# A change to a kernel

A Trainium2 kernel in raw Bass. Each change is traced through the code before it is run; then its result is given, and at the end why.

## The inputs

From the reference program:

~~~python
kernel_name = 'mk_prb_d1_jaxref_r4_4adf6a'
~~~

The reference program's inputs, by name, type and shape:

~~~text
L0_attn_x: float32 [1, 2048, 512]
L0_attn_x_q: float32 [1, 1, 512]
L0_attn_x_k: float32 [1, 1, 512]
L0_attn_x_v: float32 [1, 1, 512]
L0_attn_Wq: float32 [512, 512]
L0_attn_Wk: float32 [512, 512]
L0_attn_Wv: float32 [512, 512]
L0_attn_emb0: float32 [1, 1, 512]
L0_attn_emb1: float32 [1, 1, 512]
L0_ffn_Wr: float32 [64, 512]
L0_ffn_router_bias: float32 [64]
L0_ffn_affinity: float32 [64, 4]
L0_ffn_te_W1: float32 [256, 512]
L0_ffn_te_b1: float32 [256]
L0_ffn_te_W2: float32 [4, 256]
L0_ffn_te_b2: float32 [4]
L0_ffn_Wg: float32 [64, 512, 128]
L0_ffn_Wu: float32 [64, 512, 128]
L0_ffn_Wd: float32 [64, 128, 512]
L0_ffn_Sg: float32 [2, 512, 512]
L0_ffn_Su: float32 [2, 512, 512]
L0_ffn_Sd: float32 [2, 512, 512]
~~~

## The kernel

This version passes the check below. Parts that the changes do not touch are left out, as marked.

~~~python
from contextlib import ExitStack, contextmanager
import concourse.bass as bass
from concourse import mybir
ALU = mybir.AluOpType
# ... lines 5 to 10 stand in the diff
U32 = mybir.dt.uint32
P = 128
N = 2048
D = 512
DC = D // P
NT = N // P
CH = 512
NCH = N // CH
TPC = CH // P
H = 8
DH = D // H
VW = DH + 1
E = 64
K = 4
F = 128
NS = 8
SLOTS = NT * NS
SCORES_FREE, PROBS_FREE, SUMS_FREE, ROWS_FREE = 2, 4, 2, 2
WCOLS = DC * 2 * F + D
EPS = 1e-5
THRESHOLD = 0.001
ND = 4
assert (K * N + E * (P - 1)) // P <= SLOTS <= P
ROW_E0, ROW_E1, ROW_AFF, ROW_RB, ROW_B2 = 0, D, 2 * D, 2 * D + ND * E, 2 * D + ND * E + E
# ... lines 35 to 37 left out
def at_least(eng, sem, value):
    if not (isinstance(value, int) and value <= 0):
        eng.wait_ge(sem, value)
class Own:
    def __init__(self, eng, sem):
        self.eng, self.sem, self.base, self.n = eng, sem, 0, 0
    def mark(self, ins):
        ins.then_inc(self.sem, 1)
        self.n += 1
    def wait(self):
        self.eng.wait_ge(self.sem, self.base + self.n)
    def step(self, ins):
        self.mark(ins)
        self.wait()
    @contextmanager
    def loop(self, trips, per_trip, first=0):
# ... lines 54 to 59 left out
def slot_steps(step, loop):
    for f in range(NS + 1):
        step(0, f, 0)
    with loop(NT - 2) as i:
        for f in range(1, NS + 1):
            step(i * NS, f, i)
    for f in range(1, NS):
# ... lines 67 to 125 stand in the diff
        ident = sb("ident", [P, P])
        iota_e = sb("iota_e", [P, E])
        iota_s = sb("iota_s", [P, P], F16)
        tok_i = sb("tok_i", [P, NT])
        part_i = sb("part_i", [P, 1])
        before = sb("before", [P, P], BF16)
# ... lines 132 to 152 left out
        eid_row = sb("eid_row", [1, SLOTS], I32)
        slotf = sb("slotf", [P, K, NT])
        sloti = sb("sloti", [P, NT, K], U32)
        hii = sb("hii", [P, K, NT], I32)
        hif = sb("hif", [P, K, NT])
        lof = sb("lof", [P, K, NT])
# ... lines 159 to 168 stand in the diff
        dve_own, act_own, pool_own = sem("dve_own"), sem("act_own"), sem("pool_own")
        consts = sem("consts")
        var_eps, rstd_ok, xn_ok, xn_out = sem("var_eps"), sem("rstd_ok"), sem("xn_ok"), sem("xn_out")
        xT_ps, xT_ok, xm_ok = sem("xT_ps"), sem("xT_ok"), sem("xm_ok")
        lg_ps, h1_ps, h1_ok, h1b_ok, z_ps, z_ok, z_exp = (sem(n) for n in (
            "lg_ps", "h1_ps", "h1_ok", "h1b_ok", "z_ps", "z_ok", "z_exp"))
        lg_shift, lg_exp, onehot_ok, rank_ps, count_ps = (sem(n) for n in (
            "lg_shift", "lg_exp", "onehot_ok", "rank_ps", "count_ps"))
        pair_ok, list_ps, eid_ok, eid_ps, idx_ok, eidrow_ok, route_read = (sem(n) for n in (
# ... lines 178 to 193 stand in the diff
        block = ctx.enter_context(nc.Block())
        chunks = list(range(NCH))[::-1]
        units = [(hh, c) for hh in range(2) for c in chunks]
        pairs = [(v, p) for v, (_, c) in enumerate(units) for p in range(2 * (c + 1))]
        NU, NP = len(units), len(pairs)
        first_pair = [min(n for n, (w, _) in enumerate(pairs) if w == v) for v in range(NU)]
        def last_of(v):
            return first_pair[v] + 2 * (units[v][1] + 1)
# ... lines 202 to 204 left out
        def _(sp):
            xv = x.rearrange("(t p) d -> p t d", p=P)
            for g in range(NCH):
                sp.dma_start(xs[:, g * TPC:(g + 1) * TPC, :], xv[:, g * TPC:(g + 1) * TPC, :]).then_inc(x_in[g], 16)
            sp.dma_start(cols_sb[:, :], cols).then_inc(cols_in, 16)
            sp.dma_start(wr_sb, wr).then_inc(wr_in, 16)
            sp.dma_start(te1_sb, te1).then_inc(te_in, 16)
            sp.dma_start(te2_sb[:, :, :], te2).then_inc(te_in, 16)
            for m in range(3):
                sp.dma_start(wq_sb[:, m], wqkv[m]).then_inc(w_in[m], 16)
            sp.dma_start(rows_sb[:, :], rows.to_broadcast([P, ROW_COLS])).then_inc(rows_in, 16)
            xnv = xn_dram.rearrange("(t p) d -> p t d", p=P)
# ... lines 217 to 257 stand in the diff
                sp.dma_start(ov[:, c * TPC:(c + 1) * TPC, :], acc[:, c * TPC:(c + 1) * TPC, :]).then_inc(fin_out, 16)
            sp.wait_ge(fin_out, 16 * NCH)
        @block.gpsimd
        def _(pool):
            own = Own(pool, pool_own)
            own.mark(pool.memset(ident[:, :], 0.0))
            own.mark(pool.memset(ones_b[:, :], 1.0))
            own.mark(pool.memset(before[:, :], 1.0))
# ... lines 266 to 272 stand in the diff
            own.step(pool.iota(part_i[:, :], [[0, 1]], base=0, channel_multiplier=1, allow_small_or_imprecise_dtypes=True))
            own.step(pool.affine_select(out=ident[:, :], in_=ident[:, :], compare_op=ALU.not_equal, fill=1.0, base=0,
                                        pattern=[[-1, P]], channel_multiplier=1))
            pool.affine_select(out=before[:, :], in_=before[:, :], compare_op=ALU.is_gt, fill=0.0, base=0,
                               pattern=[[1, P]], channel_multiplier=-1).then_inc(consts, 1)
            for g in range(NCH):
# ... lines 279 to 282 left out
            for c in range(NCH):
                pool.wait_ge(xT_ok, (c + 1) * TPC)
                if c:
                    pool.wait_ge(mixed[1], c)
# ... lines 287 to 296 left out
            def gather(s, r):
                own.step(pool.tensor_copy(idx_now[:, r:r + 1], idx[:, bass.ds(s, 1)]))
                pool.nop(nofuse=True)
                pool.indirect_dma_start(out=xg[:, r, :], out_offset=None, in_=xn_dram,
                                        in_offset=bass.IndirectOffsetOnAxis(ap=idx_now[:, r:r + 1], axis=0)).then_inc(
                    xg_in[r], 16)
            pool.wait_ge(xn_out, 16 * NCH)
            pool.wait_ge(idx_ok, 1)
# ... lines 305 to 307 left out
            def step(base, f, i):
                s = base + f
                if f and (not isinstance(s, int) or s + 3 < SLOTS):
                    pool.wait_ge(gt_ps, s)
                    gather(s + 3, (f + 3) % 4)
# ... lines 313 to 318 stand in the diff
                own.step(pool.tensor_copy(idx_now[:, q % 2 * K:q % 2 * K + K], sloti[:, bass.ds(m * -TPC + (NT - TPC + q), 1), :].rearrange("p t k -> p (t k)")))
                pool.nop(nofuse=True)
                for k in range(K):
                    pool.indirect_dma_start(
                        out=yrows[:, q % 2, k, :], out_offset=None, in_=y_dram,
                        in_offset=bass.IndirectOffsetOnAxis(ap=idx_now[:, q % 2 * K + k:q % 2 * K + k + 1], axis=0)).then_inc(
                        yrows_in[q % 2], 16)
            with own.loop(H // 2, TPC) as m:
                for v, (hh, c) in enumerate(units):
                    if v % NCH < 2:
                        gather_rows(m, 2 * hh + v % NCH)
                    for q in range(2):
                        n = first_pair[v] + 2 * c + q
                        pool.wait_ge(p_ok, m * NP + (n + 1 + SCORES_FREE))
# ... lines 333 to 340 left out
        def _(act):
            own = Own(act, act_own)
            for t in range(NT):
                act.wait_ge(xT_ps, t + 1)
                act.activation(xnT[:, :, 1 + t * P:1 + (t + 1) * P], psum[:, t % 2, :].rearrange("p (c n) -> p c n", c=DC),
                               ACT.Copy).then_inc(xT_ok, 1)
            act.wait_ge(h1_ps, 1)
            act.wait_ge(cols_in, 16)
            for j in range(2):
                g = act.activation(h1[:, j:j + 1], psum[:, 6, j:j + 1], ACT.Gelu, bias=cols_sb[:, COL_B1 + j:COL_B1 + j + 1],
                                   scale=1.0 / N)
            g.then_inc(h1_ok, 1)
            def values(c):
# ... lines 354 to 399 stand in the diff
                    o = first_column(units[v][1], p)
                    act.wait_ge(s_ps, m * NP + (n + 1))
                    act.wait_ge(pv_ps, m * NP + (n + 1))
                    act.activation(pr[:, n % 4, :, o:CH], psum[:, 2 * (n % 2):2 * (n % 2) + 2, o:CH], ACT.Exp,
                                   scale=4.0).then_inc(p_ok, 1)
        @block.tensor
        def _(pe):
            pe.wait_ge(consts, 1)
            for t in range(NT):
                pe.wait_ge(xn_ok, t + 1)
                at_least(pe, xT_ok, t - 1)
                for d in range(DC):
                    mm = pe.transpose(psum[:, t % 2, d * P:(d + 1) * P], xs[:, t, d * P:(d + 1) * P], ident[:, :])
                mm.then_inc(xT_ps, 1)
            pe.wait_ge(wr_in, 16)
            pe.wait_ge(xT_ok, NT)
            for t in range(NT):
                for d in range(DC):
                    mm = pe.matmul(psum[:, 4 + t // 8, (t % 8) * E:(t % 8 + 1) * E], xnT[:, d, 1 + t * P:1 + (t + 1) * P],
# ... lines 419 to 422 left out
            for j in range(2):
                for d in range(DC):
                    mm = pe.matmul(psum[:, 6, j:j + 1], te1_sb[:, d, j * P:(j + 1) * P], xm[:, 0, d:d + 1],
                                   start=d == 0, stop=d == DC - 1)
            mm.then_inc(h1_ps, 1)
            def project(c):
                for m in range(3):
                    pe.wait_ge(w_in[m], 16)
                    pe.wait_ge(vmixed if m == 2 else mixed[m], c + 1)
                    for n in range(DC):
# ... lines 433 to 440 left out
                        for d in range(DC):
                            if m < 2:
                                mm = pe.matmul(psum[:, u % 4, :], wq_sb[:, m, d, n * P:(n + 1) * P], mix[:, m, d, :],
                                               start=d == 0, stop=d == DC - 1)
                            else:
                                mm = pe.matmul(psum[:, u % 4, :], mix[:, 2, d, n * P:(n + 1) * P], wq_sb[:, 2, d, :],
# ... lines 447 to 450 left out
            for j in range(2):
                mm = pe.matmul(psum[:, 7, 0:ND], h1b[:, j, :], te2_sb[:, j, :], start=j == 0, stop=j == 1)
# ... lines 453 to 455 left out
            for m, w in ((0, before), (1, ones_b)):
                for b in range(2):
                    for k in range(K):
                        mm = pe.matmul(psum[:, 4 + 2 * m + b, :], w[:, :], oh[:, k, b * 8:(b + 1) * 8, :].rearrange("p t e -> p (t e)"),
                                       start=k == 0, stop=k == K - 1)
                mm.then_inc(count_ps if m else rank_ps, 1)
            project(2)
            for n in range(K * NT):
                pe.wait_ge(pair_ok, n + 1)
                mm = pe.matmul(psum[:, 4, 0:P], list_a[:, n % 4, :], list_b[:, n % 4, :], start=n == 0, stop=n == K * NT - 1)
                mm.then_inc(list_ps, 1)
            pe.wait_ge(eid_ok, 1)
            pe.matmul(psum[0:1, 6, 0:P], eid[:, :], ident[:, :], start=True, stop=True).then_inc(eid_ps, 1)
# ... lines 469 to 526 stand in the diff
                    v, p = pairs[n]
# ... lines 528 to 538 stand in the diff
                    v, p = pairs[n]
                    hh, c = units[v]
                    pe.wait_ge(p_ok, m * NP + (n + 1 + SCORES_FREE))
                    if p >= 2 * c:
# ... lines 543 to 545 left out
                    for j in range(2):
                        o = max(2 * p + j - TPC * c, 0) * P
                        mm = pe.matmul(psum[0:VW, 4 + v % 2, o:CH], vst[:, hh, 2 * p + j, :], pr[:, n % 4, j, o:CH],
                                       start=2 * p + j == 0, stop=2 * p + j == TPC * (c + 1) - 1)
                    mm.then_inc(pv_ps, 1)
                def back(v):
                    pe.wait_ge(oT_ok, m * NU + (v + 1 + SUMS_FREE))
                    pe.wait_ge(o_read, m * NU + (v + 1))
                    for t in range(TPC):
                        mm = pe.transpose(psum[:, 6 + v % 2, t * VW:(t + 1) * VW], osb[:, t * P:(t + 1) * P], ident[0:VW, 0:VW])
# ... lines 556 to 566 left out
        def _(dve):
# ... lines 568 to 586 left out
            dve.tensor_tensor(xm[:, 0, :], xm[:, 0, :], xm[:, 1, :], ALU.add).then_inc(xm_ok, 1)
            def shift_mix(m, c):
                dve.wait_ge(xx_ok, c + 1)
                if c:
                    dve.wait_ge(proj_ps, (c - 1) * 3 * DC + (m + 1) * DC)
                for d in range(DC):
                    ins = dve.scalar_tensor_tensor(mix[:, m, d], xx[:, d], cols_sb[:, m * DC + d:m * DC + d + 1],
                                                   xnT[:, d, c * CH + 1:(c + 1) * CH + 1], ALU.mult, ALU.add)
                ins.then_inc(mixed[m], 1)
            def trigger(m, c):
                for n in range(DC):
                    u = c * 3 * DC + m * DC + n
                    dve.wait_ge(proj_ps, u + 1)
                    own.mark(dve.tensor_scalar(low, psum[:, u % 4, :], THRESHOLD, 0.5, ALU.is_gt, ALU.subtract))
# ... lines 601 to 608 stand in the diff
            dve.wait_ge(h1_ok, 1)
            for j in range(2):
                ins = dve.tensor_copy(h1b[:, j, :], h1[:, j:j + 1].to_broadcast([P, P]))
            ins.then_inc(h1b_ok, 1)
# ... lines 613 to 619 left out
            dve.tensor_scalar(td[:, 8:9], td[:, 10:11], -1.0, None, ALU.mult).then_inc(z_ok, 1)
# ... lines 621 to 642 left out
            for k in range(K):
                ins = dve.tensor_tensor(oh[:, k], iota_e[:, :].unsqueeze(1).to_broadcast([P, NT, E]),
# ... lines 645 to 687 left out
            def pair(n):
# ... lines 689 to 691 left out
                dve.tensor_scalar(list_b[:, n % 4, :], iota_s[:, :], hif[:, k, t:t + 1], tok_i[:, t:t + 1],
                                  ALU.is_equal, ALU.mult).then_inc(pair_ok, 1)
# ... lines 694 to 696 left out
            for n in range(K * NT):
                pair(n)
            dve.wait_ge(list_ps, K * NT)
            dve.tensor_copy(idx[:, :], psum[:, 4, 0:P]).then_inc(idx_ok, 1)
            dve.wait_ge(eid_ps, 1)
# ... lines 702 to 744 stand in the diff
            dve.nop(nofuse=True).then_inc(o_read, SUMS_FREE)
            dve.nop(nofuse=True).then_inc(o_ps, 1)
            dve.nop(nofuse=True).then_inc(combined, ROWS_FREE)
            for c in chunks:
                dve.wait_ge(acc_in[c], 16)
            def combine(m, q):
                tile = m * -TPC + (NT - TPC + q)
                dve.wait_ge(yrows_in[q % 2], m * (16 * K * 2) + 16 * K * (q // 2 + 1))
                dst = acc[:, bass.ds(tile, 1), :].rearrange("p a d -> p (a d)")
                for k in range(K):
                    ins = dve.scalar_tensor_tensor(dst, yrows[:, q % 2, k, :], wgt[:, k, bass.ds(tile, 1)], dst, ALU.mult, ALU.add)
                    if k < K - 1:
                        own.step(ins)
                ins.then_inc(combined, 1)
                dve.wait_ge(combined, m * TPC + (q + 1 + ROWS_FREE))
            with own.loop(H // 2, NU * 2 + TPC * (K - 1)) as m:
                for v, (hh, c) in enumerate(units):
# ... lines 762 to 782 stand in the diff
        dve.tensor_scalar(xs[:, t, :], xs[:, t, :], mv[:, t, 0:1], rstd[:, t:t + 1], ALU.subtract, ALU.mult).then_inc(xn_ok, 1)
def kernel(**inputs):
    import numpy as np
    import concourse.bacc as bacc
# ... lines 787 to 819 left out
~~~

## The check

Each version is built for the chip and then run in the instruction-level simulator with its race detector on. The run must end, and the outputs must be finite and agree with the reference within bounds. A version can fail by a data race, a semaphore race, a deadlock, NaN or inf, wrong values, a read of memory that it has not written, or a refusal by the build. The simulator fills memory that was never written with NaN and refuses most reads of bytes that still belong to an earlier tile.

## Change 1, to the kernel above

~~~diff
--- before.py
+++ after.py
@@ -5,6 +5,7 @@
 ACT = mybir.ActivationFunctionType
 AX_X = mybir.AxisListType.X
 F32 = mybir.dt.float32
+F32R = mybir.dt.float32r
 BF16 = mybir.dt.bfloat16
 F16 = mybir.dt.float16
 I32 = mybir.dt.int32
@@ -67,59 +68,17 @@
         step((NT - 1) * NS, f, NT - 1)
 def build(nc, x, wqkv, cols, rows, wr, te1, te2, wshared, wexperts, out):
     with ExitStack() as ctx:
-        def sb(name, shape, dt=F32):
-            return ctx.enter_context(nc.sbuf_tensor(name, shape, dt))
+        def sb(name, shape, dt=F32, phase=ctx):
+            return phase.enter_context(nc.sbuf_tensor(name, shape, dt))
         def sem(name):
             return ctx.enter_context(nc.semaphore(name))
         xn_dram = nc.dram_tensor("xn_dram", [N, D], F32, kind="Internal").ap()
         part_dram = nc.dram_tensor("part_dram", [NT, P, D], F32, kind="Internal").ap()
         y_dram = nc.dram_tensor("y_dram", [SLOTS * P, D], F32, kind="Internal").ap()
+        q_dram = nc.dram_tensor("q_dram", [D, N], BF16, kind="Internal").ap()
+        k_dram = nc.dram_tensor("k_dram", [D, N], BF16, kind="Internal").ap()
+        v_dram = nc.dram_tensor("v_dram", [H, P, NT, VW], F32, kind="Internal").ap()
         y_slots = y_dram.rearrange("(s p) d -> s p d", p=P)
-        reg_a = sb("reg_a", [P, NS * WCOLS])
-        wq_sb = reg_a[:, 0:3 * DC * D].rearrange("p (m c n) -> p m c n", m=3, c=DC)
-        mix = reg_a[:, 3 * DC * D:6 * DC * D].rearrange("p (m c n) -> p m c n", m=3, c=DC)
-        sw = reg_a[:, :].rearrange("p (u n) -> p u n", u=NS)
-        acc = reg_a[:, 0:NT * D].rearrange("p (t d) -> p t d", t=NT)
-        yrows = reg_a[:, NT * D:NT * D + 2 * K * D].rearrange("p (b k d) -> p b k d", b=2, k=K)
-        reg_b = sb("reg_b", [P, NT * D])
-        xs = reg_b[:, :].rearrange("p (t d) -> p t d", t=NT)
-        lg = reg_b[:, 0:1024].rearrange("p (t e) -> p t e", t=NT)
-        lb = reg_b[:, 1024:2048].rearrange("p (t e) -> p t e", t=NT)
-        ex = reg_b[:, 2048:3072].rearrange("p (t e) -> p t e", t=NT)
-        pos = reg_b[:, 3072:4096].rearrange("p (t e) -> p t e", t=NT)
-        prod = reg_b[:, 4096:5120].rearrange("p (t e) -> p t e", t=NT)
-        oh = reg_b[:, 5120:7168].bitcast(BF16).rearrange("p (k t e) -> p k t e", k=K, t=NT)
-        cum = reg_b[:, 7168:8192].rearrange("p (t e) -> p t e", t=NT)
-        ew = reg_b[:, 0:4 * WCOLS].rearrange("p (r n) -> p r n", r=4)
-        xg = reg_b[:, 4 * WCOLS:4 * WCOLS + 4 * D].rearrange("p (r d) -> p r d", r=4)
-        reg_c = sb("reg_c", [P, 4608])
-        xx = reg_c[:, 0:DC * CH].rearrange("p (c n) -> p c n", c=DC)
-        low = reg_c[:, 2048:2304].bitcast(BF16)
-        high = reg_c[:, 2304:2560].bitcast(BF16)
-        te1_sb = reg_c[:, 2560:3584].rearrange("p (c n) -> p c n", c=DC)
-        wr_sb = reg_c[:, 3584:3840].rearrange("p (c n) -> p c n", c=DC)
-        h1b = reg_c[:, 3840:4096].rearrange("p (j n) -> p j n", j=2)
-        list_a = reg_c[:, 4096:4352].bitcast(F16).rearrange("p (r n) -> p r n", r=4)
-        list_b = reg_c[:, 4352:4608].bitcast(F16).rearrange("p (r n) -> p r n", r=4)
-        xgT = reg_c[:, 0:1024].rearrange("p (b c n) -> p b c n", b=2, c=DC)
-        xst = reg_c[:, 1024:1536].rearrange("p (c n) -> p c n", c=DC)
-        sg = reg_c[:, 1536:1792].rearrange("p (u n) -> p u n", u=2)
-        hb = reg_c[:, 1792:2048].rearrange("p (u n) -> p u n", u=2)
-        hT = reg_c[:, 2048:2304].rearrange("p (u n) -> p u n", u=2)
-        ysb = reg_c[:, 2304:3328].rearrange("p (b n) -> p b n", b=2)
-        psh = reg_c[:, 3328:3840]
-        xt = reg_c[:, 3840:4352]
-        pr = reg_c[:, 0:4096].rearrange("p (r j n) -> p r j n", r=4, j=2)
-        xo = reg_c[:, 4096:4352].rearrange("p (t d) -> p t d", t=TPC)
-        rden = reg_c[:, 4352:4356]
-        XW = N + 8
-        xnT_t = sb("xnT", [P, DC * XW])
-        xnT = xnT_t[:, :].rearrange("p (c n) -> p c n", c=DC)
-        keys = xnT_t[:, 0:N].bitcast(BF16).rearrange("p (h n) -> p h n", h=2)
-        vst = xnT_t[:, N:N + 2 * NT * VW].rearrange("p (h t v) -> p h t v", h=2, t=NT)
-        osb = xnT_t[0:VW, N + 2 * NT * VW:N + 2 * NT * VW + CH]
-        bits = [sb("qbits", [P, DC, N], BF16), sb("kbits", [P, DC, N], BF16)]
-        vals = sb("vals", [P, NT, H * VW])
         rows_sb = sb("rows_sb", [P, ROW_COLS])
         cols_sb = sb("cols_sb", [P, COL_COLS])
         te2_sb = sb("te2_sb", [P, 2, ND])
@@ -159,10 +118,64 @@
         idx = sb("idx", [P, SLOTS], U32)
         idx_now = sb("idx_now", [P, 2 * K], U32)
         psum = ctx.enter_context(nc.psum_tensor("psum", [P, 8, CH], F32))
+        with ExitStack() as front:
+            reg_b = sb("reg_b", [P, NT * D], phase=front)
+            reg_c = sb("reg_c", [P, 4608], phase=front)
+            XW = N + 8
+            xnT = sb("xnT", [P, DC, XW], phase=front)
+            reg_a = sb("reg_a", [P, 6 * DC * D], phase=front)
+            bits = [sb("qbits", [P, DC, N], BF16, front), sb("kbits", [P, DC, N], BF16, front)]
+            vals = sb("vals", [P, H, NT, VW], phase=front)
+        wq_sb = reg_a[:, 0:3 * DC * D].rearrange("p (m c n) -> p m c n", m=3, c=DC)
+        mix = reg_a[:, 3 * DC * D:6 * DC * D].rearrange("p (m c n) -> p m c n", m=3, c=DC)
+        xs = reg_b[:, :].rearrange("p (t d) -> p t d", t=NT)
+        lg = reg_b[:, 0:1024].rearrange("p (t e) -> p t e", t=NT)
+        lb = reg_b[:, 1024:2048].rearrange("p (t e) -> p t e", t=NT)
+        ex = reg_b[:, 2048:3072].rearrange("p (t e) -> p t e", t=NT)
+        pos = reg_b[:, 3072:4096].rearrange("p (t e) -> p t e", t=NT)
+        prod = reg_b[:, 4096:5120].rearrange("p (t e) -> p t e", t=NT)
+        oh = reg_b[:, 5120:7168].bitcast(BF16).rearrange("p (k t e) -> p k t e", k=K, t=NT)
+        cum = reg_b[:, 7168:8192].rearrange("p (t e) -> p t e", t=NT)
+        xx = reg_c[:, 0:DC * CH].rearrange("p (c n) -> p c n", c=DC)
+        te1_sb = reg_c[:, 2560:3584].rearrange("p (c n) -> p c n", c=DC)
+        wr_sb = reg_c[:, 3584:3840].rearrange("p (c n) -> p c n", c=DC)
+        h1b = reg_c[:, 3840:4096].rearrange("p (j n) -> p j n", j=2)
+        list_a = reg_c[:, 2048:2304].bitcast(F16).rearrange("p (r n) -> p r n", r=4)
+        list_b = reg_c[:, 2304:2560].bitcast(F16).rearrange("p (r n) -> p r n", r=4)
+        low, high = reg_c[:, 4096:4352].bitcast(BF16), reg_c[:, 4352:4608].bitcast(BF16)
+        with ExitStack() as middle:
+            sraw = sb("sraw", [P, 2 * WCOLS + 16], phase=middle)
+            eraw = sb("eraw", [P, 4, WCOLS], phase=middle)
+            xg = sb("xg", [P, 4, D], phase=middle)
+            ew_r = [sb(f"ew_r{b}", [P, 2, WCOLS], F32R, middle) for b in range(2)]
+            xT_r = sb("xT_r", [P, 2, 2, DC, P], F32R, middle)
+            xst_r = sb("xst_r", [P, 2, DC, P], F32R, middle)
+            xtile = sb("xtile", [P, D], phase=middle)
+            h_r = sb("h_r", [P, 2, 2, P], F32R, middle)
+            hb = sb("hb", [P, 2, F], phase=middle)
+            sg = sb("sg", [P, 2, F], phase=middle)
+            ysb = sb("ysb", [P, 2, D], phase=middle)
+            psh = sb("psh", [P, D], phase=middle)
+            xt = sb("xt", [P, D], phase=middle)
+            sw_r = sb("sw_r", [P, NS, 2, WCOLS], F32R, middle)
+        with ExitStack() as end:
+            keys = sb("keys", [DH, 2, N], BF16, end)
+            queries = sb("queries", [DH, 2, N], BF16, end)
+            vst = sb("vst", [P, 2, NT, VW], phase=end)
+            osb_t = sb("osb", [VW, CH], phase=end)
+            xo = sb("xo", [P, TPC, DH], phase=end)
+            rden = sb("rden", [P, TPC], phase=end)
+            pr = sb("pr", [P, 4, 2, CH], phase=end)
+            acc = sb("acc", [P, NT, D], phase=end)
+            yrows = sb("yrows", [P, 2, K, D], phase=end)
+        osb = osb_t[:, :]
         def gate_up(w, c):
             return w[:, c * 2 * F:(c + 1) * 2 * F]
         def down(w):
             return w[:, DC * 2 * F:WCOLS]
+        UP, DOWN, ALL = slice(0, DC * 2 * F), slice(DC * 2 * F, WCOLS), slice(0, WCOLS)
+        def as_f32(ap):
+            return ap.bitcast(F32)
         x_in = [sem(f"x_in{g}") for g in range(NCH)]
         rows_in, cols_in, te_in, wr_in = sem("rows_in"), sem("cols_in"), sem("te_in"), sem("wr_in")
         w_in = [sem(f"w_in{m}") for m in range(3)]
@@ -178,16 +191,21 @@
             "pair_ok", "list_ps", "eid_ok", "eid_ps", "idx_ok", "eidrow_ok", "route_read"))
         xx_ok, mixed, vmixed = sem("xx_ok"), [sem("mixed_q"), sem("mixed_k")], sem("vmixed")
         proj_ps, bits_read, v_read = sem("proj_ps"), sem("bits_read"), sem("v_read")
-        sw_in = [sem(f"sw_in{f}") for f in range(NS)]
+        sw_in = [sem(f"sw_in{b}") for b in range(2)]
         ew_in = [sem(f"ew_in{r}") for r in range(4)]
         xg_in = [sem(f"xg_in{r}") for r in range(4)]
-        gt_ps, xgT_ok, stage_ok = sem("gt_ps"), sem("xgT_ok"), sem("stage_ok")
-        gu_ps, silu_ok, h_ok, hT_ps, hT_ok = ([sem(f"{n}_moe"), sem(f"{n}_shared")] for n in (
-            "gu_ps", "silu_ok", "h_ok", "hT_ps", "hT_ok"))
+        bits_ok, bits_out, v_out = sem("bits_ok"), sem("bits_out"), sem("v_out")
+        xtile_in, st_ps, gt_ps = sem("xtile_in"), sem("st_ps"), sem("gt_ps")
+        x_high, x_low, st_high, st_low = sem("x_high"), sem("x_low"), sem("st_high"), sem("st_low")
+        eup_high, eup_low, edn_high, edn_low = sem("eup_high"), sem("eup_low"), sem("edn_high"), sem("edn_low")
+        sw_high, sw_low = sem("sw_high"), sem("sw_low")
+        gu_ps, silu_ok, h_ok, hT_ps, hT_high, hT_low = ([sem(f"{n}_moe"), sem(f"{n}_shared")] for n in (
+            "gu_ps", "silu_ok", "h_ok", "hT_ps", "hT_high", "hT_low"))
         y_ps, y_ok, y_out = sem("y_ps"), sem("y_ok"), [sem("y_out0"), sem("y_out1")]
         sh_ps, part_ok, part_out, xt_in = sem("sh_ps"), sem("part_ok"), sem("part_out"), sem("xt_in")
         sh_read = sem("sh_read")
-        staged, acc_in, combined = sem("staged"), [sem(f"acc_in{c}") for c in range(NCH)], sem("combined")
+        head_in = [sem("head_in0"), sem("head_in1")]
+        acc_in, combined = [sem(f"acc_in{c}") for c in range(NCH)], sem("combined")
         yrows_in = [sem("yrows_in0"), sem("yrows_in1")]
         s_ps, p_ok, masked, pv_ps, oT_ok, o_ps, o_read, unit_ok, fin_out = (sem(n) for n in (
             "s_ps", "p_ok", "masked", "pv_ps", "oT_ok", "o_ps", "o_read", "unit_ok", "fin_out"))
@@ -217,41 +235,82 @@
             for g in range(NCH):
                 sp.wait_ge(xn_ok, (g + 1) * TPC)
                 sp.dma_start(xnv[:, g * TPC:(g + 1) * TPC, :], xs[:, g * TPC:(g + 1) * TPC, :]).then_inc(xn_out, 16)
-            def load_expert(s, slot_in_ring):
+            def load_expert(s, r):
                 e = sp.value_load(eid_row[0:1, bass.ds(s, 1)], min_val=0, max_val=E - 1)
-                sp.dma_start(ew[:, slot_in_ring, :], wexperts[bass.ds(e, 1)].rearrange("a p n -> p (a n)")).then_inc(
-                    ew_in[slot_in_ring], 16)
+                sp.dma_start(eraw[:, r, :], wexperts[bass.ds(e, 1)].rearrange("a p n -> p (a n)")).then_inc(ew_in[r], 16)
+            def load_shared(u):
+                sp.dma_start(sraw[:, u % 2 * WCOLS:(u % 2 + 1) * WCOLS], wshared[u]).then_inc(sw_in[u % 2], 16)
+            def store_chunk(c):
+                t = slice(c * CH, (c + 1) * CH)
+                sp.wait_ge(bits_ok, (c + 1) * 2 * DC)
+                for m, d in ((0, q_dram), (1, k_dram)):
+                    sp.dma_start(d.rearrange("(c p) n -> p c n", p=P)[:, :, t], bits[m][:, :, t]).then_inc(bits_out, 16)
+                sp.wait_ge(v_read, (c + 1) * TPC)
+                sp.wait_ge(consts, 1)
+                sp.dma_start(v_dram.rearrange("h p t v -> p h t v")[:, :, c * TPC:(c + 1) * TPC],
+                             vals[:, :, c * TPC:(c + 1) * TPC]).then_inc(v_out, 16)
+            for c in range(NCH - 1):
+                store_chunk(c)
             sp.wait_ge(eidrow_ok, 1)
             sp.wait_ge(route_read, 1)
+            sp.wait_ge(vmixed, NCH)
             for s in range(4):
                 load_expert(s, s)
+            for u in range(2):
+                load_shared(u)
+            sp.dma_start(xtile[:, :], xn_dram[0:P, :]).then_inc(xtile_in, 16)
+            store_chunk(NCH - 1)
             sp.wait_ge(proj_ps, NCH * 3 * DC)
-            for f in range(NS):
-                sp.dma_start(sw[:, f, :], wshared[f]).then_inc(sw_in[f], 16)
-            sp.dma_start(xt, x[0:P, :]).then_inc(xt_in, 16)
+            sp.dma_start(xt[:, :], x[0:P, :]).then_inc(xt_in, 16)
             def step(base, f, i):
                 s = base + f
                 if f == 0:
                     return
+                if isinstance(s, int) and s < NS - 1:
+                    sp.wait_ge(sw_low, s + 1)
+                    load_shared(s + 1)
                 sp.wait_ge(y_ok, s)
                 sp.dma_start(y_slots[bass.ds(s - 1, 1)].rearrange("a p d -> p (a d)"), ysb[:, (f - 1) % 2, :]).then_inc(
                     y_out[(f - 1) % 2], 16)
                 if not isinstance(s, int) or s + 3 < SLOTS:
+                    sp.wait_ge(edn_low, s)
                     load_expert(s + 3, (f + 3) % 4)
+                if f == 2 and not (isinstance(i, int) and i == NT - 1):
+                    sp.wait_ge(st_ps, i + 1)
+                    sp.dma_start(xtile[:, :], xn_dram[bass.ds((i + 1) * P, P), :]).then_inc(xtile_in, 16)
                 if f == NS:
                     sp.wait_ge(part_ok, i + 1)
-                    sp.dma_start(part_dram[bass.ds(i, 1)].rearrange("a p d -> p (a d)"), psh).then_inc(part_out, 16)
-                    sp.dma_start(xt, x[bass.ds((i + 1) * P, P), :]).then_inc(xt_in, 16)
+                    sp.dma_start(part_dram[bass.ds(i, 1)].rearrange("a p d -> p (a d)"), psh[:, :]).then_inc(part_out, 16)
+                    sp.dma_start(xt[:, :], x[bass.ds((i + 1) * P, P), :]).then_inc(xt_in, 16)
             slot_steps(step, lambda n: sp.Fori(1, 1 + n))
+            sp.wait_ge(edn_low, SLOTS)
+            sp.wait_ge(eup_low, SLOTS)
+            sp.wait_ge(bits_out, 16 * 2 * NCH)
+            sp.wait_ge(v_out, 16 * NCH)
+            def load_head(m, hh):
+                h = m * 2 + hh
+                for dst, d in ((queries, q_dram), (keys, k_dram)):
+                    sp.dma_start(dst[:, hh, :], d.rearrange("(h r) n -> h r n", r=DH)[bass.ds(h, 1)].rearrange(
+                        "a r n -> r (a n)")).then_inc(head_in[hh], 16)
+                sp.dma_start(vst[:, hh].rearrange("p t v -> p (t v)"), v_dram[bass.ds(h, 1)].rearrange(
+                    "a p t v -> p (a t v)")).then_inc(head_in[hh], 16)
+            load_head(0, 0)
+            load_head(0, 1)
             sp.wait_ge(y_ok, SLOTS)
             sp.dma_start(y_slots[SLOTS - 1], ysb[:, (SLOTS - 1) % 2, :]).then_inc(y_out[(SLOTS - 1) % 2], 16)
             sp.wait_ge(part_ok, NT)
-            sp.dma_start(part_dram[NT - 1], psh).then_inc(part_out, 16)
+            sp.dma_start(part_dram[NT - 1], psh[:, :]).then_inc(part_out, 16)
             sp.wait_ge(part_out, 16 * NT)
+            sp.wait_ge(y_out[0], 16 * SLOTS // 2)
+            sp.wait_ge(y_out[1], 16 * SLOTS // 2)
             sp.wait_ge(sh_ps, SLOTS)
             for c in chunks:
                 sp.dma_start(acc[:, c * TPC:(c + 1) * TPC, :],
                              part_dram[c * TPC:(c + 1) * TPC].rearrange("t p d -> p t d")).then_inc(acc_in[c], 16)
+            with sp.Fori(0, H // 2 - 1) as m:
+                for hh in range(2):
+                    sp.wait_ge(pv_ps, m * NP + (last_of(NCH * hh + NCH - 1) + PROBS_FREE))
+                    load_head(m + 1, hh)
             ov = out.rearrange("(t p) d -> p t d", p=P)
             for n, c in enumerate(chunks):
                 sp.wait_ge(unit_ok, (H // 2) * NU - NCH + n + 1)
@@ -266,7 +325,7 @@
             own.mark(pool.memset(mhalf[:, :], -0.5))
             own.mark(pool.memset(xnT[:, :, 0:1], 0.0))
             own.mark(pool.memset(ones_e[:, :], 1.0))
-            own.mark(pool.memset(vals[:, :, :].rearrange("p t (h v) -> p (t h) v", h=H)[:, :, DH:VW], 1.0))
+            own.mark(pool.memset(vals[:, :, :, :].rearrange("p h t v -> p (h t) v")[:, :, DH:VW], 1.0))
             own.mark(pool.iota(iota_e[:, :], [[1, E]], base=0, channel_multiplier=0, allow_small_or_imprecise_dtypes=True))
             own.mark(pool.iota(iota_s[:, :], [[1, P]], base=0, channel_multiplier=0, allow_small_or_imprecise_dtypes=True))
             own.mark(pool.iota(tok_i[:, :], [[P, NT]], base=0, channel_multiplier=1, allow_small_or_imprecise_dtypes=True))
@@ -313,6 +372,7 @@
             slot_steps(step, lambda n: own.loop(n, NS, 1))
             pool.wait_ge(y_out[0], 16 * SLOTS // 2)
             pool.wait_ge(y_out[1], 16 * SLOTS // 2)
+            pool.wait_ge(part_out, 16 * NT)
             pool.wait_ge(sh_ps, SLOTS)
             def gather_rows(m, q):
                 pool.wait_ge(combined, m * TPC + (q - 1 + ROWS_FREE))
@@ -354,46 +414,81 @@
                 for t in range(TPC):
                     u = c * 3 * DC + 2 * DC + t
                     act.wait_ge(proj_ps, u + 1)
-                    act.activation(vals[:, c * TPC + t, :].rearrange("p (h v) -> p h v", h=H)[:, :, 0:DH],
+                    act.activation(vals[:, :, c * TPC + t, 0:DH],
                                    psum[:, u % 4, :].rearrange("p (h v) -> p h v", h=H), ACT.Sigmoid).then_inc(v_read, 1)
             values(0)
             act.wait_ge(z_ok, 1)
             act.activation(td[:, 4:8], td[:, 0:4], ACT.Exp, bias=td[:, 8:9], accum_out=td[:, 9:10]).then_inc(z_exp, 1)
             act.wait_ge(lg_shift, 1)
             act.activation(ex, ex, ACT.Exp).then_inc(lg_exp, 1)
-            for c in range(1, NCH):
+            for c in range(1, NCH - 1):
                 values(c)
-            def tokens(s, f):
+            def expert_high(s, f, cols, done, used):
+                act.wait_ge(ew_in[f % 4], 16 * (s // 4 + 1) if isinstance(s, int) else (s - f % 4) * 4 + 16)
+                at_least(act, used, s - 1)
+                act.activation(ew_r[f % 2][:, 0, cols], eraw[:, f % 4, cols], ACT.Copy).then_inc(done, 1)
+            def shared_high(u):
+                act.wait_ge(sw_in[u % 2], 16 * (u // 2 + 1))
+                if u == 2:
+                    act.wait_ge(bits_out, 16 * 2 * NCH)
+                    act.wait_ge(v_out, 16 * NCH)
+                act.activation(sw_r[:, u, 0], sraw[:, u % 2 * WCOLS:(u % 2 + 1) * WCOLS], ACT.Copy).then_inc(sw_high, 1)
+            def tokens_high(s, f):
                 act.wait_ge(gt_ps, s + 1)
                 at_least(act, gu_ps[0], s - 1)
-                act.activation(xgT[:, f % 2], psum[:, 0, :].rearrange("p (c n) -> p c n", c=DC), ACT.Copy).then_inc(xgT_ok, 1)
-            def stage(i):
-                act.activation(xst, xnT[:, :, bass.ds(i * P + 1, P)], ACT.Copy).then_inc(stage_ok, 1)
+                act.activation(xT_r[:, f % 2, 0], psum[:, 0, :].rearrange("p (c n) -> p c n", c=DC), ACT.Copy).then_inc(x_high, 1)
+            def tile_high(i):
+                act.wait_ge(st_ps, i + 1)
+                act.activation(xst_r[:, 0], psum[:, 0, :].rearrange("p (c n) -> p c n", c=DC), ACT.Copy).then_inc(st_high, 1)
             def silu(kind, s):
                 act.wait_ge(gu_ps[kind], s + 1)
                 at_least(act, h_ok[kind], s)
                 act.activation(sg[:, kind], psum[:, 1 + kind, 0:F], ACT.Silu).then_inc(silu_ok[kind], 1)
+            def hidden_high(kind, s):
+                act.wait_ge(hT_ps[kind], s + 1)
+                at_least(act, y_ps if kind == 0 else sh_ps, s)
+                act.activation(h_r[:, kind, 0], psum[:, 3 + kind, 0:P], ACT.Copy).then_inc(hT_high[kind], 1)
             def rows_out(y, f):
                 act.wait_ge(y_ps, y + 1)
                 at_least(act, y_out[f % 2], 16 * (y // 2) if isinstance(y, int) else (y - f % 2) * 8)
                 act.activation(ysb[:, f % 2], psum[:, 5 + f % 2, :], ACT.Copy).then_inc(y_ok, 1)
-            stage(0)
-            tokens(0, 0)
+            act.wait_ge(bits_ok, NCH * 2 * DC)
+            act.wait_ge(idx_ok, 1)
+            act.wait_ge(mixed[1], NCH)
+            act.wait_ge(vmixed, NCH)
+            expert_high(0, 0, UP, eup_high, gu_ps[0])
+            expert_high(0, 0, DOWN, edn_high, y_ps)
+            values(NCH - 1)
+            act.wait_ge(proj_ps, NCH * 3 * DC)
+            shared_high(0)
+            tile_high(0)
+            tokens_high(0, 0)
             def step(base, f, i):
                 s = base + f
+                more = not isinstance(s, int) or s + 1 < SLOTS
+                if more:
+                    expert_high(s + 1, f + 1, UP, eup_high, gu_ps[0])
                 silu(0, s)
                 if f:
+                    hidden_high(1, s - 1)
+                if more:
+                    tokens_high(s + 1, f + 1)
+                if f:
                     rows_out(s - 1, f - 1)
-                if not isinstance(s, int) or s + 1 < SLOTS:
-                    tokens(s + 1, f + 1)
+                if more:
+                    expert_high(s + 1, f + 1, DOWN, edn_high, y_ps)
+                if isinstance(s, int) and s + 1 < NS:
+                    shared_high(s + 1)
                 silu(1, s)
-                if f == NS - 1 and not (isinstance(i, int) and i == NT - 1):
-                    stage(i + 1)
+                hidden_high(0, s)
+                if f == NS - 1 and more:
+                    tile_high(i + 1)
             slot_steps(step, lambda n: act.Fori(1, 1 + n))
+            hidden_high(1, SLOTS - 1)
             rows_out(SLOTS - 1, SLOTS - 1)
-            act.wait_ge(y_out[0], 16 * SLOTS // 2)
-            act.wait_ge(y_out[1], 16 * SLOTS // 2)
-            act.wait_ge(part_out, 16 * NT)
+            act.wait_ge(edn_low, SLOTS)
+            act.wait_ge(eup_low, SLOTS)
+            act.wait_ge(gt_ps, SLOTS)
             act.nop(nofuse=True).then_inc(p_ok, SCORES_FREE)
             with act.Fori(0, H // 2) as m:
                 for n, (v, p) in enumerate(pairs):
@@ -469,58 +564,81 @@
             project(3)
             def transpose_tokens(s, f):
                 pe.wait_ge(xg_in[f % 4], 16 * (s // 4 + 1) if isinstance(s, int) else (s - f % 4) * 4 + 16)
-                at_least(pe, xgT_ok, s)
+                at_least(pe, x_low, s)
                 for d in range(DC):
                     mm = pe.transpose(psum[:, 0, d * P:(d + 1) * P], xg[:, f % 4, d * P:(d + 1) * P], ident[:, :])
                 mm.then_inc(gt_ps, 1)
+            def transpose_tile(i, slots):
+                pe.wait_ge(xtile_in, i * 16 + 16)
+                at_least(pe, x_low, slots)
+                for d in range(DC):
+                    mm = pe.transpose(psum[:, 0, d * P:(d + 1) * P], xtile[:, d * P:(d + 1) * P], ident[:, :])
+                mm.then_inc(st_ps, 1)
+            def in_parts(dst, lhs, rhs, first, last):
+                for n, (a, b) in enumerate(((1, 0), (0, 1), (0, 0))):
+                    mm = pe.matmul(dst, lhs[a], rhs[b], start=first and n == 0, stop=last and n == 2)
+                return mm
             def up(kind, s, lhs, w):
                 at_least(pe, h_ok[kind], s)
                 for d in range(DC):
-                    mm = pe.matmul(psum[:, 1 + kind, 0:2 * F], lhs[:, d, :], gate_up(w, d), start=d == 0, stop=d == DC - 1)
+                    mm = in_parts(psum[:, 1 + kind, 0:2 * F], [lhs[:, a, d, :] for a in range(2)],
+                                  [gate_up(w[:, b], d) for b in range(2)], d == 0, d == DC - 1)
                 mm.then_inc(gu_ps[kind], 1)
             def transpose_hidden(kind, s):
                 pe.wait_ge(h_ok[kind], s + 1)
-                at_least(pe, hT_ok[kind], s)
+                at_least(pe, hT_low[kind], s)
                 pe.transpose(psum[:, 3 + kind, 0:P], hb[:, kind, :], ident[:, :]).then_inc(hT_ps[kind], 1)
             def down_expert(y, f):
-                pe.wait_ge(hT_ok[0], y + 1)
+                pe.wait_ge(edn_low, y + 1)
+                pe.wait_ge(hT_low[0], y + 1)
                 at_least(pe, y_ok, y - 1)
-                pe.matmul(psum[:, 5 + f % 2, :], hT[:, 0, :], down(ew[:, f % 4]), start=True, stop=True).then_inc(y_ps, 1)
+                w = ew_r[f % 2]
+                in_parts(psum[:, 5 + f % 2, :], [h_r[:, 0, a, :] for a in range(2)], [down(w[:, b]) for b in range(2)],
+                         True, True).then_inc(y_ps, 1)
             def down_shared(y, f, tile):
-                pe.wait_ge(hT_ok[1], y + 1)
+                pe.wait_ge(hT_low[1], y + 1)
                 u = f % NS
                 if u == 0:
                     at_least(pe, sh_read, tile)
-                pe.matmul(psum[:, 7, :], hT[:, 1, :], down(sw[:, u]), start=u == 0, stop=u == NS - 1).then_inc(sh_ps, 1)
+                in_parts(psum[:, 7, :], [h_r[:, 1, a, :] for a in range(2)], [down(sw_r[:, u, b]) for b in range(2)],
+                         u == 0, u == NS - 1).then_inc(sh_ps, 1)
             pe.wait_ge(idx_ok, 1)
             pe.wait_ge(eidrow_ok, 1)
             pe.wait_ge(bits_read, NCH * 2 * DC)
             pe.wait_ge(v_read, NT)
+            transpose_tile(0, 0)
+            pe.wait_ge(st_low, 1)
             transpose_tokens(0, 0)
             def step(base, f, i):
                 s = base + f
-                pe.wait_ge(xgT_ok, s + 1)
-                pe.wait_ge(ew_in[f % 4], 16 * (s // 4 + 1) if isinstance(s, int) else (s - f % 4) * 4 + 16)
-                up(0, s, xgT[:, f % 2], ew[:, f % 4])
+                pe.wait_ge(x_low, s + 1)
+                pe.wait_ge(eup_low, s + 1)
+                up(0, s, xT_r[:, f % 2], ew_r[f % 2])
                 if f:
                     down_expert(s - 1, f - 1)
                     transpose_hidden(1, s - 1)
-                if not isinstance(s, int) or s + 1 < SLOTS:
-                    transpose_tokens(s + 1, f + 1)
                 u = f % NS
                 tile = i if f < NS else i + 1
                 if u == 0:
-                    pe.wait_ge(stage_ok, tile + 1)
-                pe.wait_ge(sw_in[u], 16)
-                up(1, s, xst, sw[:, u])
+                    pe.wait_ge(st_low, tile + 1)
+                if not isinstance(s, int) or s + 1 < SLOTS:
+                    transpose_tokens(s + 1, f + 1)
+                if isinstance(s, int) and s < NS:
+                    pe.wait_ge(sw_low, s + 1)
+                up(1, s, xst_r, sw_r[:, u])
                 if f:
                     down_shared(s - 1, f - 1, i)
                 transpose_hidden(0, s)
+                if f == NS - 1 and (not isinstance(s, int) or s + 1 < SLOTS):
+                    transpose_tile(i + 1, s + 2)
             slot_steps(step, lambda n: pe.Fori(1, 1 + n))
             down_expert(SLOTS - 1, SLOTS - 1)
             transpose_hidden(1, SLOTS - 1)
             down_shared(SLOTS - 1, SLOTS - 1, NT - 1)
-            pe.wait_ge(xgT_ok, SLOTS)
+            pe.wait_ge(x_low, SLOTS)
+            pe.wait_ge(h_ok[0], SLOTS)
+            pe.wait_ge(h_ok[1], SLOTS)
+            pe.wait_ge(hT_low[0], SLOTS)
             pe.nop(nofuse=True).then_inc(pv_ps, PROBS_FREE)
             with pe.Fori(0, H // 2) as m:
                 def scores(n):
@@ -528,11 +646,11 @@
                     hh, c = units[v]
                     o = first_column(c, p)
                     if n == first_pair[v] and v % NCH == 0:
-                        pe.wait_ge(staged, m * 2 + (hh + 1))
+                        pe.wait_ge(head_in[hh], m * 48 + 48)
                     pe.wait_ge(p_ok, m * NP + (n + 1))
                     for j in range(2):
                         mm = pe.matmul(psum[:, 2 * (n % 2) + j, o:CH], keys[:, hh, (2 * p + j) * P:(2 * p + j + 1) * P],
-                                       bits[0][:, :, c * CH + o:(c + 1) * CH][:, bass.ds(m, 1), :].rearrange("p a n -> p (a n)"),
+                                       queries[:, hh, c * CH + o:(c + 1) * CH],
                                        start=True, stop=True)
                     mm.then_inc(s_ps, 1)
                 def weighted(n):
@@ -601,8 +719,9 @@
                     dve.tensor_scalar(high, psum[:, u % 4, :], -THRESHOLD, 0.5, ALU.is_ge, ALU.subtract).then_inc(bits_read, 1)
                     dve.wait_ge(bits_read, c * 2 * DC + m * DC + n + 1)
                     own.wait()
-                    own.step(dve.tensor_tensor_scan(bits[m][:, n, c * CH:(c + 1) * CH], high, low,
-                                                    bits[m][:, n, c * CH - 1:c * CH] if c else -0.5, ALU.min, ALU.max))
+                    dve.tensor_tensor_scan(bits[m][:, n, c * CH:(c + 1) * CH], high, low,
+                                           bits[m][:, n, c * CH - 1:c * CH] if c else -0.5, ALU.min, ALU.max).then_inc(bits_ok, 1)
+                    dve.wait_ge(bits_ok, c * 2 * DC + m * DC + n + 1)
             dve.wait_ge(cols_in, 16)
             shift_mix(0, 0)
             shift_mix(1, 0)
@@ -702,43 +821,64 @@
             dve.tensor_copy(eid_row[:, :], psum[0:1, 6, 0:P]).then_inc(eidrow_ok, 1)
             for m in range(2):
                 trigger(m, 3)
+            def expert_low(s, f, cols, high, done):
+                dve.wait_ge(high, s + 1)
+                dve.tensor_tensor(ew_r[f % 2][:, 1, cols], eraw[:, f % 4, cols], as_f32(ew_r[f % 2][:, 0, cols]),
+                                  ALU.subtract).then_inc(done, 1)
+            def shared_low(u):
+                dve.wait_ge(sw_high, u + 1)
+                dve.tensor_tensor(sw_r[:, u, 1], sraw[:, u % 2 * WCOLS:(u % 2 + 1) * WCOLS], as_f32(sw_r[:, u, 0]),
+                                  ALU.subtract).then_inc(sw_low, 1)
+            def tokens_low(s, f):
+                dve.wait_ge(x_high, s + 1)
+                dve.tensor_tensor(xT_r[:, f % 2, 1], psum[:, 0, :].rearrange("p (c n) -> p c n", c=DC),
+                                  as_f32(xT_r[:, f % 2, 0]), ALU.subtract).then_inc(x_low, 1)
+            def tile_low(i):
+                dve.wait_ge(st_high, i + 1)
+                dve.tensor_tensor(xst_r[:, 1], psum[:, 0, :].rearrange("p (c n) -> p c n", c=DC), as_f32(xst_r[:, 0]),
+                                  ALU.subtract).then_inc(st_low, 1)
             def hidden(kind, s):
                 dve.wait_ge(silu_ok[kind], s + 1)
                 at_least(dve, hT_ps[kind], s)
                 dve.tensor_tensor(hb[:, kind], psum[:, 1 + kind, F:2 * F], sg[:, kind], ALU.mult).then_inc(h_ok[kind], 1)
-            def hidden_T(kind, s):
-                dve.wait_ge(hT_ps[kind], s + 1)
-                at_least(dve, y_ps if kind == 0 else sh_ps, s)
-                dve.tensor_copy(hT[:, kind], psum[:, 3 + kind, 0:P]).then_inc(hT_ok[kind], 1)
+            def hidden_low(kind, s):
+                dve.wait_ge(hT_high[kind], s + 1)
+                dve.tensor_tensor(h_r[:, kind, 1], psum[:, 3 + kind, 0:P], as_f32(h_r[:, kind, 0]),
+                                  ALU.subtract).then_inc(hT_low[kind], 1)
             def shared_out(i):
                 dve.wait_ge(sh_ps, (i + 1) * NS)
                 dve.wait_ge(xt_in, 16 * (i + 1))
                 at_least(dve, part_out, 16 * i)
-                dve.tensor_tensor(psh, psum[:, 7, :], xt, ALU.add).then_inc(sh_read, 1)
+                dve.tensor_tensor(psh[:, :], psum[:, 7, :], xt[:, :], ALU.add).then_inc(sh_read, 1)
                 dve.wait_ge(sh_read, i + 1)
-                dve.tensor_tensor(psh, psh, rows_sb[:, ROW_E0:ROW_E0 + D], ALU.add).then_inc(part_ok, 1)
+                dve.tensor_tensor(psh[:, :], psh[:, :], rows_sb[:, ROW_E0:ROW_E0 + D], ALU.add).then_inc(part_ok, 1)
+            expert_low(0, 0, UP, eup_high, eup_low)
+            expert_low(0, 0, DOWN, edn_high, edn_low)
+            shared_low(0)
+            tile_low(0)
+            tokens_low(0, 0)
             def step(base, f, i):
                 s = base + f
+                more = not isinstance(s, int) or s + 1 < SLOTS
+                if more:
+                    expert_low(s + 1, f + 1, UP, eup_high, eup_low)
                 hidden(0, s)
                 if f:
-                    hidden_T(1, s - 1)
+                    hidden_low(1, s - 1)
+                if more:
+                    tokens_low(s + 1, f + 1)
+                    expert_low(s + 1, f + 1, DOWN, edn_high, edn_low)
+                if isinstance(s, int) and s + 1 < NS:
+                    shared_low(s + 1)
                 hidden(1, s)
                 if f == NS:
                     shared_out(i)
-                hidden_T(0, s)
+                hidden_low(0, s)
+                if f == NS - 1 and more:
+                    tile_low(i + 1)
             slot_steps(step, lambda n: dve.Fori(1, 1 + n))
-            hidden_T(1, SLOTS - 1)
+            hidden_low(1, SLOTS - 1)
             shared_out(NT - 1)
-            dve.wait_ge(gu_ps[1], SLOTS)
-            dve.wait_ge(stage_ok, NT)
-            for hh in range(2):
-                dve.memset(keys[DH - DH * hh:2 * DH - DH * hh, hh, :].bitcast(U32), 0)
-            def stage(m, hh):
-                rows_ = slice(DH * hh, DH * hh + DH)
-                dve.tensor_copy(keys[rows_, hh, :], bits[1][rows_, bass.ds(m, 1), :].rearrange("p a n -> p (a n)"))
-                dve.tensor_copy(vst[:, hh], vals[:, :, bass.ds(m * (2 * VW) + hh * VW, VW)]).then_inc(staged, 1)
-            stage(0, 0)
-            stage(0, 1)
             own.step(dve.tensor_tensor(rows_sb[:, ROW_E1:ROW_E1 + D], rows_sb[:, ROW_E1:ROW_E1 + D],
                                        rows_sb[:, ROW_E0:ROW_E0 + D], ALU.subtract))
             dve.nop(nofuse=True).then_inc(oT_ok, SUMS_FREE)
@@ -762,21 +902,19 @@
                     dve.wait_ge(pv_ps, m * NP + (last_of(v) + PROBS_FREE))
                     dve.wait_ge(o_ps, m * NU + (v + 1))
                     dve.tensor_copy(osb, psum[0:VW, 4 + v % 2, :]).then_inc(oT_ok, 1)
-                    if v % NCH == NCH - 1:
-                        stage((m + 1) % (H // 2), hh)
                     if v % NCH in (1, 2):
                         dve.wait_ge(unit_ok, m * NU + v)
                         combine(m, 2 * hh + v % NCH - 1)
                     dve.wait_ge(o_ps, m * NU + (v + 2))
                     o = psum[:, 6 + v % 2, 0:TPC * VW].rearrange("p (t v) -> p t v", v=VW)
-                    own.step(dve.reciprocal(rden, o[:, :, DH]))
-                    dve.tensor_tensor(xo, o[:, :, 0:DH], rden.unsqueeze(2).to_broadcast([P, TPC, DH]), ALU.mult).then_inc(o_read, 1)
+                    own.step(dve.reciprocal(rden[:, :], o[:, :, DH]))
+                    dve.tensor_tensor(xo[:, :, :], o[:, :, 0:DH], rden[:, :].unsqueeze(2).to_broadcast([P, TPC, DH]), ALU.mult).then_inc(o_read, 1)
                     dve.wait_ge(o_read, m * NU + (v + 1 + SUMS_FREE))
                     own.step(dve.tensor_tensor(
-                        xo, xo, rows_sb[:, bass.ds(m * (2 * DH) + (ROW_E1 + hh * DH), DH)].unsqueeze(1).to_broadcast([P, TPC, DH]),
+                        xo[:, :, :], xo[:, :, :], rows_sb[:, bass.ds(m * (2 * DH) + (ROW_E1 + hh * DH), DH)].unsqueeze(1).to_broadcast([P, TPC, DH]),
                         ALU.mult))
                     dst = acc[:, c * TPC:(c + 1) * TPC, bass.ds(m * (2 * DH) + hh * DH, DH)]
-                    dve.tensor_tensor(dst, dst, xo, ALU.add).then_inc(unit_ok, 1)
+                    dve.tensor_tensor(dst, dst, xo[:, :, :], ALU.add).then_inc(unit_ok, 1)
 def normalise(dve, g, rstd_ok, xn_ok, xs, mv, rstd):
     dve.wait_ge(rstd_ok, g + 1)
     for t in range(g * TPC, (g + 1) * TPC):
~~~

### Trace

1. The hunks, in order.
- `F32R` is added.
- The old regions go. DRAM `q_dram`, `k_dram` and `v_dram` come in.
- Three successive SBUF phases (front, middle, end) share addresses.
- Semaphores are re-declared.
- SP: chunk stores, raw loads, `xtile`, `load_head`.
- Pool: `vals` layout, one `part_out` wait.
- ACT: high parts, `tile_high`, new order.
- PE: three-product matmuls, `transpose_tile` in bank 0, heads from `queries`.
- DVE: `bits_ok`, low parts, `stage` removed, `rden[:, :]`-style views.

2. Space, in bytes per partition, with WCOLS = 1536. Front: 32768 + 18432 + 32896 + 49152 + 2·16384 + 33280 = 199296. The old set was the same six sizes (`reg_a` 8·1536·4 = 49152), so 199296 again. Middle: sraw 12352, eraw 24576, xg 8192, ew_r 24576, xT_r 8192, xst_r 4096, xtile 2048, h_r 2048, hb 1024, sg 1024, ysb 4096, psh 2048, xt 2048, sw_r 98304 = 194624. End is about 93.3 KB. The peak is unchanged.

3. Offsets from the common base.
- Front: reg_b 0, reg_c 32768, xnT 51200, reg_a 84096, qbits 133248, kbits 149632, vals 166016.
- Middle: sraw 0, eraw 12352, xg 36928, ew_r 45120, xT_r 69696, xst_r 77888, xtile 81984, h_r 84032, hb 86080, ysb 88128, psh 92224, xt 94272, sw_r 96320 (12288 per unit).
- End: keys 0, queries 8192, vst 16384, osb 24704, xo 26752, pr about 27.8K, acc about 44.2K, yrows about 77K to 93.3K.

4. Front to middle, SP loads. eraw slot 3 (30784 to 36928) overlaps `xx`, and xtile overlaps `xnT` chunk 3. SP waits `eidrow_ok`, `route_read` and `vmixed` at NCH, but not `mixed[1]`. Could DVE's `shift_mix(1, 3)` still be reading? After the `eid_row` copy only `trigger(m, 3)` follows, and that needs project(3), hence `mixed`. So `shift_mix(·, 3)` precedes `eidrow_ok` on DVE, a strict FIFO by the Trainium skill's ScalarE/VectorE queue statement. Closed. Low and high move to reg_c 4096 and the lists to 2048; neither overlaps another live view.

5. `xtile` reads `xn_dram`, which needs `xn_out`. SP itself has no such wait printed. The routing views tile all of reg_b over `xs`, and their writers must follow the xn stores; the printed passing code writes `oh` and the rest before `eidrow_ok`. The exact wait is in lines left out, so this is strongly implied rather than shown.

6. Pool's xg overlaps xx, the lists and te1. `idx_ok` follows `list_ps` 64 and, on DVE, `shift_mix(·, 3)`; Pool's own reads of xx come earlier on Pool, and the wait of `own.step` in `gather`, on a later Pool instruction, covers them before the DMA. ew_r overlaps h1b, low/high and xnT: ACT waits `bits_ok` 32, `idx_ok`, `mixed[1]` 4, `vmixed` 4. All of these hold.

7. sw_r. Unit 0 (96320 to 108608) lies over `wq_sb`; `act.wait_ge(proj_ps, NCH * 3 * DC)` precedes. Unit 2 ends at 133184, inside reg_a. Unit 3 reaches qbits and units 5 to 7 reach vals. At u == 2 ACT waits `bits_out` 128 and `v_out` 64, matching 2·4·16 and 4·16. `values(3)` runs before, so `store_chunk(3)` can be issued.

8. Startup cycle? ACT waits `bits_ok` 32, which needs project(3) q and k, needing only bits_read and v_read through chunk 2. Its `ew_in` comes from SP after `eidrow_ok`; SP's earlier `store_chunk(2)` needs v_read 12, and `values(2)` runs before. SP's chunk 3 store comes after the expert loads. No cycle.

9. Slot loop, s = 0 to 128 excluded. At s, ACT's UP for s+1 waits `gu_ps[0]` ≥ s, the last reader of that parity (slot s−1). DOWN waits `y_ps` ≥ s, likewise. `ew_in` for s' = i·8+9 with f' = 9: (s'−1)·4+16 is right. SP reloads slot s+3 after `edn_low` ≥ s, so slot s−1 is fully read, UP included by DVE order.

10. Bank 0. At s = 7 PE transposes tokens 8, then `transpose_tile(1, 9)` waits `x_low` 9, so bank 0 is free. At s = 8, `st_low` 2 is waited before tokens 9 are transposed. `tile_high(1)` waits `st_ps` 2, which follows `up(1, 7)` on PE, so xst_r is not overwritten early. The same at s = 119, and s = 127 skips by `more`. xtile's refill at f == 2 waits `st_ps` i+1.

11. Hang in a step? For s = 8: PE up(0,8), down(7), transpose_hidden(1,7), tokens 9, up(1,8), then `down_shared(7)` needing `hT_low[1]` 8. ACT gives hidden_high(1,7) straight after silu(0,8), DVE gives hidden_low after hidden(0,8). `shared_out(0)` then meets sh_ps 8. SP at s = 8 waits part_ok 1, and nothing before that needs a later SP item. `load_shared(2)` at s = 1 waits sw_low 2, produced in DVE step 0; buffer 0 is then read. Closed.

12. Operands. The low subtraction takes one PSUM input and one SBUF input, legal by the Trainium skill's PSUM page. Both matmul operands are F32R and written as F32R by ACT and DVE. `in_parts` starts only on the first product, so a bank's accumulation is one group. The dropped product is low times low, which is small.

13. Middle to end. keys, queries and vst overlap sraw and eraw: SP waits `edn_low` and `eup_low` 128, and sw_low 8 precedes on DVE. pr overlaps eraw and xg: ACT waits both plus `gt_ps` 128. acc overlaps ew_r and xT_r: `y_ok` and `sh_ps` at 128. yrows overlaps xst_r, h_r, ysb, psh: `y_out`, `part_out` and `sh_ps` on Pool.

14. ACT's removed `y_out` waits: a nop's increment is no completion signal, per the Trainium skill's PSUM page. Could `scores` write a bank still read? Banks 0 to 3 are guarded by PE's `x_low`, `h_ok` and `hT_low[0]`. Bank 4 is covered by `hT_low[1]` inside `down_shared(127)`. Bank 6 (row 127) is rewritten by `back(0)` only after real Exp increments, later on ACT than `rows_out`. Closed.

15. Heads. Three DMAs give 48 per head and trip; PE waits m·48+48. `load_head(m + 1, hh)` waits pv_ps through the head's last unit plus 4, so no reload meets an unfinished wait or read. Rows h·64 match the old chunk m, half hh. The ones column of vals is stored after `consts`. `bits_out` and `v_out` precede the first load. K = 64 needs no zeroed half, so the removed memsets are not missed.

16. No fault was found. The riskiest new access is the tile transposed through bank 0 between token transposes, closed by `pe.wait_ge(st_low, tile + 1)`. What remains is step 5's unseen wait and builder rules for F32R and phase reuse. The forecast is a pass.

Verdict before the run: it passes the check (chance of passing: 77 in 100).

### Result

The version passed the check.

## Why change 1 passed

A near version failed with a data race:

~~~text
RaceCondition: Single-core race (core 0)
WRITE(yrows) without proper synchronization with prior op READ(psh) that updates part_out to 256, but this WRITE only waited on part_out >= 240. Both are SDMA packets (numbered per (queue, engine) ring, over the whole run, in the order their producers registered them): prior is packets on HWDGE queue of SP (qSPDynamicHW) engines 0,1,2,3,4,5,6,7,8,9,10,11,12,13,14,15 (#345 on engine 0); current is packets on SWDGE queue 0 (qPoolDynamic) engines 0,1,2,3,4,5,6,7,8,9,10,11,12,13,14,15 (#135 on engine 0): different DMA queues, and nothing but a waited semaphore orders packets across queues. Remedy: [cut]
[cut]
~~~

From that version to this one:

~~~diff
--- before.py
+++ after.py
@@ -373,4 +373,5 @@
             pool.wait_ge(y_out[0], 16 * SLOTS // 2)
             pool.wait_ge(y_out[1], 16 * SLOTS // 2)
+            pool.wait_ge(part_out, 16 * NT)
             pool.wait_ge(sh_ps, SLOTS)
             def gather_rows(m, q):
~~~

The place closest to breaking is the end-phase `yrows` laid over the middle-phase `psh`. Summed from the printed shapes, `psh` takes bytes 92224 to 94272 per partition and `yrows` about 77K to 93.3K, so buffer 1's last gathered row shares about 1,100 bytes with `psh`. SP's last store of `psh`, `sp.dma_start(part_dram[NT - 1], psh[:, :])`, reads `psh` and lifts `part_out` to 256.

In the near version Pool has no wait of its own on `part_out`. The first gathers pass on `combined`, which DVE raises by `ROWS_FREE` in a nop placed before its `acc_in` waits. What Pool inherits likely comes through DVE's `shared_out(15)`, whose `at_least(dve, part_out, 16 * i)` gives 240. The message says exactly that: WRITE(yrows) waited on `part_out >= 240`, while READ(psh) updates it to 256, on a different DMA queue.

The added `pool.wait_ge(part_out, 16 * NT)` asks for 256, so the store has finished reading before Pool issues a gather. SP's own wait for 256 does not reach the first gathers: DVE inherits it through `acc_in`, after its nop has already raised `combined`.

The deciding rule is in the message: "nothing but a waited semaphore orders packets across queues". The Trainium skill's DMA page agrees: nothing orders DMAs across engines, and the completion semaphore is the author's ordering.

On a chip. No chip run of this version is shown, and a pass in the simulator leaves that open.

The trace in hindsight. The forecast was right. Step 13 decided it: it puts `yrows` over `psh` and names `part_out` among Pool's waits, though without 256 against 240. Step 16 ranked the bank 0 tile transpose as riskier; the near version's run points to step 13's overlap.

Step 8 is false in "needing only bits_read and v_read through chunk 2": with `psum[:, u % 4, :]`, project(3)'s k units reuse the banks of chunk 3's own q units, so chunk 3's q reads are needed as well. DVE supplies them in `trigger(0, 3)`, so no cycle follows; the exact guard is left out.

Step 12's "one PSUM input and one SBUF input" holds only for `tokens_low`, `tile_low` and `hidden_low`. `expert_low` and `shared_low` read two SBUF inputs, which the limit on PSUM inputs does not touch.

Step 5 rested on left-out lines for `xn_out`. The pass settles that doubt, and step 16's about F32R and phase reuse, for this build and simulator only.

To carry over. When a buffer is placed over one that an earlier DMA reads, check that the engine issuing the new writes waits for that DMA's final semaphore count or inherits it through another engine. A count inherited through another engine can be one transfer short, here 240 of 256.
